# A change to a kernel

A Trainium2 kernel in raw Bass. Each change is traced through the code before it is run; then its result is given, and at the end why.

## The inputs

From the reference program:

~~~python
kernel_name = 'mk_flamingo_gated_d2_seqx_r2_d05e49'
~~~

The reference program's inputs, by name, type and shape:

~~~text
x: float32 [2, 2048, 512]
ctx_1024: float32 [2, 77, 512]
mask_BxS2_bf0: bool [2, 77]
g_xattn: float32 [2]
g_ffn: float32 [2]
L0_xattn_W: float32 [512, 512]
L0_xattn_b: float32 [512]
L0_ffn_w_up: float32 [2048, 512]
L0_ffn_w_down: float32 [512, 2048]
L1_xattn_Wq: float32 [512, 512]
L1_xattn_bq: float32 [512]
L1_xattn_Wkv: float32 [512, 1024]
L1_xattn_bkv: float32 [1024]
L1_xattn_Wout: float32 [512, 512]
L1_xattn_bout: float32 [512]
L1_ffn_gate_w: float32 [2048, 512]
L1_ffn_up_w: float32 [2048, 512]
L1_ffn_down_w: float32 [512, 2048]
L1_ffn_s_in: float32 [1]
L1_ffn_s_in_down: float32 [1]
~~~

## The kernel

This version passes the check below. Parts that the changes do not touch are left out, as marked.

~~~python
import numpy as np
import concourse.bass as bass
from concourse import mybir
from contextlib import ExitStack
F32, F16, BF16, F8 = mybir.dt.float32, mybir.dt.float16, mybir.dt.bfloat16, mybir.dt.float8e4
U8, U16, U32 = mybir.dt.uint8, mybir.dt.uint16, mybir.dt.uint32
ALU = mybir.AluOpType
ACT = mybir.ActivationFunctionType
AX = mybir.AxisListType
P = 128
B, S, D = 2, 2048, 512
M = 77
F = 2048
KD = D // P
KF = F // P
TILES = 4
T = TILES * P
GROUPS = B * S // T
HEADS, HD = 16, 32
HC = P // HD
NC = HEADS // HC
BLOCK = 16
PIECES = F * D // (P * F)
LN_EPS, RMS_EPS = 1e-5, 1e-8
FP4_MAX, FP8_MAX = 6.0, 448.0
SHRINK = 2.0 ** -14
ROUND8 = 1.5 * 2.0 ** 20
SLOT_UP, SLOT_DOWN = 0, KF
SLOT_SQ, SLOT_MS = KF + 2, KF + 3
SLOT_DOWN2 = [KF + 4 * (t + 1) for t in range(TILES)]
SLOT_NORM3 = SLOT_DOWN2[-1] + 1
SLOT_T3, SLOT_Q = SLOT_NORM3 + 1, SLOT_NORM3 + 2
SLOTS = SLOT_Q + NC + 1
SLOT_X4 = 8
TILE_AT = [9 + 7 * t for t in range(TILES)]
GU_AT = {TILE_AT[t] + n: 4 * t + n for t in range(TILES) for n in range(4)}
QUANT_PARTS = 5
QUANT_AT = {TILE_AT[t] + 4 + i: (t, q) for t in range(TILES) for i, q in enumerate(((0, 1, 2), (3, 4)))}
POST_AT = {TILE_AT[t] + (11 if t < TILES - 1 else 8): t for t in range(TILES)}
PREP_SLOTS = SLOT_NORM3
FP4_PIECES = [(n, i) for n in range(3) for i in range(PIECES)]
N_PARTS = QUANT_PARTS * len(FP4_PIECES)
PREP_AT = {s: [divmod(j, QUANT_PARTS) for j in range(N_PARTS * s // PREP_SLOTS, N_PARTS * (s + 1) // PREP_SLOTS)]
           for s in range(PREP_SLOTS)}
TURN_AT = {s: [m for m in range(2 * PIECES) if (m, QUANT_PARTS - 1) in PREP_AT[s]] for s in range(PREP_SLOTS)}
NORM1_AT = 2
START1 = (3, 4, 9, 10)
VAR2_AT = START1[-1] + 7
NORM2_AT = VAR2_AT + 2
T2_AT = [NORM2_AT + 1 + t for t in range(TILES)]
STEPS = max(TILES * NC + 10, T2_AT[-1] + 2)
DVE_STEPS = 128
RADD = bass.bass_isa.ReduceOp.add
RMAX = bass.bass_isa.ReduceOp.max
def build(nc, x, ctx_t, ctx_n, mask, gates, s_in_r, w0, w0_t, b0_c, w_up_t, w_dn_t, wq, bq_c, wkv, bk_c,
          bv_r, wout, bout_r, gate_w, up_w, down_w, out):
    with ExitStack() as ctx:
        def sb(name, shape, dt):
            return ctx.enter_context(nc.sbuf_tensor(name, shape, dt))
        w_up = sb("w_up", [P, KD, F], F8)
        w_dn = sb("w_dn", [P, KF, D], F8)
        w_gate = sb("w_gate", [P, KD, F], BF16)
        w_gup = sb("w_gup", [P, KD, F], BF16)
        w_down = sb("w_down", [P, KF, D], BF16)
        w_q = [sb(f"w_q{i}", [P, KD, D], F16) for i in range(2)]
        w_o = [sb(f"w_o{i}", [P, KD, D], F16) for i in range(2)]
        keys0 = [sb(f"keys0{i}", [P, KD, B, M], F16) for i in range(2)]
        vals0 = [sb(f"vals0{i}", [M, B, D], F16) for i in range(2)]
        keys1 = [sb(f"keys1{i}", [P, B, NC, HC, M], F16) for i in range(2)]
        vals1 = [sb(f"vals1{i}", [M, B, D], F16) for i in range(2)]
        row_one = sb("row_one", [P, P], F16)
# ... lines 72 to 75 left out
        ident = sb("ident", [P, P], F32)
        ident_b = sb("ident_b", [P, P], BF16)
        ones = sb("ones", [P, 1], F32)
        powers = sb("powers", [P, 2, TILES], F32)
        def cols(name, n):
            return sb(name, [P, n], F32)
# ... lines 82 to 100 left out
        def f32_at(at, n):
            return region[:, at:at + 2 * n].bitcast(F32)
        qt = [region[:, i * KD * T:(i + 1) * KD * T].rearrange("p (c t) -> p c t", c=NC) for i in range(2)]
        q32 = f32_at(2 * KD * T, 2 * T).rearrange("p (r t) -> p r t", r=2)
        at = 2 * KD * T + 4 * T
# ... lines 106 to 108 left out
        at = half + 2 * TILES * D
        p3 = f32_at(at, 2 * HC * M).rearrange("p (r h m) -> p r h m", r=2, h=HC)
        at += 4 * HC * M
        ot = [region[:, 2 * half - (2 - i) * D:2 * half - (1 - i) * D].rearrange("p (k t) -> p k t", k=KD)
# ... lines 113 to 126 left out
        rs3, rr3 = sb("rs3", [P, 2, HEADS], F32), cols("rr3", HEADS)
        hid = sb("hid", [P, F], F32)
        pair = sb("pair", [P, 2, F], F16)
        code, hq = pair[:, 0, :], pair[:, 1, :].bitcast(BF16)
        spare = pair[:, :, :].rearrange("p r f -> p (r f)").bitcast(F32)
        xqt = sb("xqt", [P, KD, T], BF16)
        hqt = sb("hqt", [P, KF, P], BF16)
        th = sb("th", [P, 2, D], F32)
        NB = F // BLOCK
        amax, sc, ex, sr = (cols(n, NB) for n in ("amax", "sc", "ex", "sr"))
        sc_b = sb("sc_b", [P, NB], BF16)
        kept = [w_down[:, 0:2, :].rearrange("p a d -> p (a d)")[:, 2 * NB * (m % 4):2 * NB * (m % 4 + 1)].bitcast(F32)
                if m < 4 else
                w_down[:, 2:4, :].rearrange("p a d -> p (a d)")[:, 2 * NB * (m % 4):2 * NB * (m % 4 + 1)].bitcast(F32)
                if m < 8 else
                hqt[:, :, :].rearrange("p a d -> p (a d)")[:, 2 * NB * (m % 4):2 * NB * (m % 4 + 1)].bitcast(F32)
                for m in range(len(FP4_PIECES))]
        piece_in = (hid[:, :], x3[:, :, :].rearrange("p t d -> p (t d)"))
        ct = xb[:, 0:2, :].rearrange("p a d -> p (a d)")[:, 0:KD * B * M].rearrange("p (k n) -> p k n", k=KD)
        et = g32[:, :, :].rearrange("p a d -> p (a d)")[:, 0:KD * B * M].rearrange("p (k n) -> p k n", k=KD)
        mask_b = xqt[0:1, 2, :].bitcast(U8)[:, 0:B * M].rearrange("p (b m) -> p b m", b=B)
        w0_s = stage_w[:, 0:2048].rearrange("p (k d) -> p k d", k=KD)
        w0t_s = stage_w[:, 2048:4096].rearrange("p (k d) -> p k d", k=KD)
        wkv_s = stage_w[:, 4096:8192].rearrange("p (k d) -> p k d", k=KD)
        hid_w = hid[:, :].rearrange("p (k d) -> p k d", k=KD)
        bank = [ctx.enter_context(nc.psum_tensor(f"bank{i}", [P, D], F32)) for i in range(8)]
        bank_b = [b[:, :].bitcast(BF16) for b in bank]
        names = ("pool_step pool_const dve_step dve_const loaded_small loaded_w0 loaded_kv loaded_q loaded_x "
                 "loaded_o loaded_up loaded_dn loaded_piece0 loaded_piece1 split ctx_psum ctx_done tern_part tern_done wsum_all "
                 "wmax_part wmax_all pe_passed dve_passed piece_read piece_codes wt_psum wt_done tanh_done").split()
        per = dict(xin=32, sdev=1, var1=1, var2=1, var3=1, var4=1, rstd1=1, rstd2=1, rstd3=1, rstd4=1,
                   xn1=4, xn2=4, xn3=4, tr1=4, tr2=4, tr3=4, xh1=4, xh2=4, xh3=4, xl1=4, xl2=4, xl3=4,
                   sc1=4, nm1=4, ex1=4, p1t=4, p1h=4, p1l=4, o1=4, x1=4,
                   up=16, g32=16, hh=16, hl=16, sq=15, acc=16, ssq=1, ms=1, rms=1, dn=4, x2=4,
                   qp=4, q32=4, qh=4, ql=4, sc3=16, nm3=16, p3=16, p3t=16, p3h=16,
                   p3l=16, o3=16, on3=4, ott=4, oth=4, otl=4, out3=4, x3=4,
                   xq=1, xqp=2, xqt=2, gu=16, th=16, hg=16, hid=16, hq=4, hqp=8, hqt=8, dn4=4,
                   out4=4, stored=32)
        sm = {n: ctx.enter_context(nc.semaphore("p_" + n)) for n in names}
        sg = {n: ctx.enter_context(nc.semaphore("g_" + n)) for n in per}
        def tile_at(n, lag):
            t, c = divmod(n - lag, NC)
            return t if c == NC - 1 and 0 <= t < TILES else None
        def tile1_at(n, lag):
            return START1.index(n - lag) if n - lag in START1 else None
        def want(eng, name, g, k=None):
            eng.wait_ge(sg[name], g * per[name] + (per[name] if k is None else k))
        x_g_ap = x.rearrange("b (g t p) d -> g b p t d", t=TILES // B, p=P)
        out_g_ap = out.rearrange("b (g t p) d -> g b p t d", t=TILES // B, p=P)
        block = ctx.enter_context(nc.Block())
        @block.sync
        def _(sp):
            def load(dst, src, name):
                sp.dma_start(dst, src).then_inc(sm[name], 16)
            def load_x(g):
                for b in range(B):
                    sp.dma_start(xin[:, 2 * b:2 * b + 2, :], x_g_ap[g, b]).then_inc(sg["xin"], 16)
            def chunks(w, k):
                return w.rearrange("(k p) d -> p k d", k=k)
            def load_piece(dst, n, i, m):
                name = f"loaded_piece{m % 2}"
                w = (gate_w, up_w, down_w)[n].rearrange("(p i) d -> p i d", i=BLOCK)
                if n < 2:
                    load(dst.rearrange("p (i d) -> p i d", i=4), w[:, 4 * i:4 * i + 4, :], name)
                else:
                    load(dst.rearrange("p (i d) -> p i d", i=BLOCK), w[:, :, i * P:(i + 1) * P], name)
# ... lines 193 to 209 left out
            sp.wait_ge(sm["split"], 2)
            for m, (n, i) in enumerate(FP4_PIECES):
                if m < 2:
                    sp.wait_ge(sm["ctx_done"], 3)
                else:
                    sp.wait_ge(sm["wmax_part"], m - 1)
                load_piece(piece_in[m % 2], n, i, m)
            for m, (n, i) in enumerate(FP4_PIECES):
                if m < 2:
                    sp.wait_ge(sm["wmax_part"], len(FP4_PIECES) - 1 + m)
# ... lines 220 to 224 left out
            def store(g):
                for b in range(B):
                    want(sp, "out4", g, 2 * b + 2)
                    sp.dma_start(out_g_ap[g, b], x3[:, 2 * b:2 * b + 2, :]).then_inc(sg["stored"], 16)
            with sp.Fori(0, GROUPS - 2) as g:
# ... lines 230 to 236 left out
        def _(pool):
# ... lines 238 to 247 left out
            def root(stage, g):
                want(pool, f"var{stage}", g)
                s = 1 if stage == 4 else 0
                eng.tensor_tensor(rstd[:, s, :], ve[:, s, :], powers[:, 0, :], ALU.pow).then_inc(sg[f"rstd{stage}"], 1)
            def norms12(g):
                root(1, g)
                want(pool, "var2", g)
                eng.tensor_tensor(sdev[:, :], mv[:, 0, :, 1], powers[:, 1, :], ALU.pow).then_inc(sg["sdev"], 1)
                root(2, g)
            def phase_b(g, s4):
                for f in range(KF):
                    want(pool, "hh", g, f + 1)
                    eng.tensor_tensor(ht[1][:, f, :], g32[:, f % 2, :], ht[0][:, f, :], ALU.subtract).then_inc(sg["hl"], 1)
                    if f:
                        want(pool, "sq", g, f)
                        want(pool, "acc", g, f)
                        eng.tensor_tensor(acc[:, :], acc[:, :], sq[:, :], ALU.add).then_inc(sg["acc"], 1)
                    if f == 0 and s4 is not None:
                        root(4, s4)
                want(pool, "ms", g)
                eng.tensor_tensor(rms[:, :], ms[:, :], powers[:, 1, :], ALU.pow).then_inc(sg["rms"], 1)
                root(3, g)
# ... lines 270 to 278 left out
        def _(act):
            eng = nc.scalar
            act.wait_ge(sm["loaded_small"], 5 * 16)
            eng.activation(tg[:, :], gate_in[:, :], ACT.Tanh).then_inc(sm["tanh_done"], 1)
            for i, name in enumerate(("loaded_up", "loaded_dn")):
                act.wait_ge(sm[name], 16)
                eng.activation(w_gate[:, :, :].rearrange("p k f -> p (k f)"), stage_w, ACT.Abs,
                               accum_out=wsum[:, i:i + 1]).then_inc(sm["tern_part"], 1)
            def x_hi(stage, g, t):
                want(act, f"tr{stage}", g, t + 1)
                eng.activation(xt[0][:, :, t * P:(t + 1) * P],
                               bank[t % 2][:, :].rearrange("p (k t) -> p k t", k=KD),
                               ACT.Copy).then_inc(sg[f"xh{stage}"], 1)
            def stage1(g, n):
                if (u := tile1_at(n, 1)) is not None:
                    x_hi(1, g, u)
                if (u := tile1_at(n, 3)) is not None:
                    want(act, "nm1", g, u + 1)
                    eng.activation(p1[:, u % 2, :], bank[u % 2][:, 0:M], ACT.Exp, bias=nm1[:, u:u + 1],
                                   accum_out=rs1[:, u:u + 1]).then_inc(sg["ex1"], 1)
                if (u := tile1_at(n, 4)) is not None:
                    want(act, "p1t", g, u + 1)
                    eng.activation(pt1[0][:, u % 2, :], bank[u % 2][0:M, P:2 * P], ACT.Copy).then_inc(sg["p1h"], 1)
                if n - 1 in T2_AT:
                    x_hi(2, g, T2_AT.index(n - 1))
            def up(g, f, first):
                want(act, "up", g, f + 1)
                if f >= 2:
                    want(act, "hl", g, f - 1)
                eng.activation(g32[:, f % 2, :], bank[f % 2][:, :], ACT.Gelu).then_inc(sg["g32"], 1)
                eng.activation(ht[0][:, f, :], bank[f % 2][:, :], ACT.Gelu).then_inc(sg["hh"], 1)
                want(act, "g32", g, f + 1)
                if f == 0:
                    if not first:
                        want(act, "ssq", g - 1)
                    eng.activation(acc[:, :], g32[:, 0, :], ACT.Square).then_inc(sg["acc"], 1)
                else:
                    if f >= 2:
                        want(act, "acc", g, f)
                    eng.activation(sq[:, :], g32[:, f % 2, :], ACT.Square).then_inc(sg["sq"], 1)
            def x4_t(g):
                for h in range(2):
                    want(act, "xqp", g, h + 1)
                    eng.activation(xqt[:, :, h * 2 * P:(h + 1) * 2 * P],
                                   bank_b[6 + h].rearrange("p (k t) -> p k t", k=KD), ACT.Copy).then_inc(sg["xqt"], 1)
            def tanh4(g, u):
                want(act, "gu", g, u + 1)
                if u >= 2:
                    want(act, "hid", g, u - 1)
                eng.activation(th[:, u % 2, :], bank[4][:, :], ACT.Tanh, scale=half_cg[:, :]).then_inc(sg["th"], 1)
            def post(g, t):
                for h in range(2):
                    want(act, "hqp", g, 2 * t + h + 1)
                    if t and not h:
                        want(act, "dn4", g, t)
                    eng.activation(hqt[:, 8 * h:8 * h + 8, :], bank_b[6].rearrange("p (k t) -> p k t", k=8),
                                   ACT.Copy).then_inc(sg["hqt"], 1)
            def query(g, c):
                want(act, "qp", g, c + 1)
                if c >= 2:
                    want(act, "ql", g, c - 1)
                eng.activation(q32[:, c % 2, :], bank[2 + c % 2][:, :], ACT.Identity,
                               bias=bq[:, c:c + 1]).then_inc(sg["q32"], 1)
                eng.activation(qt[0][:, c, :], bank[2 + c % 2][:, :], ACT.Identity,
                               bias=bq[:, c:c + 1]).then_inc(sg["qh"], 1)
            def attend(g, n):
                if 2 <= n <= TILES * NC + 1:
                    m = n - 2
                    want(act, "p3t", g, m + 1)
                    if m >= 2:
                        want(act, "o3", g, m - 1)
                    eng.activation(pt3[0][0:M, m % 2], bank[6 + m % 2][0:M, :].rearrange("p (h t) -> p h t", h=HC),
                                   ACT.Copy).then_inc(sg["p3h"], 1)
                if n < TILES * NC:
                    want(act, "nm3", g, n + 1)
                    if n >= 2:
                        want(act, "p3t", g, n - 1)
                    t, c = divmod(n, NC)
                    for j in range(HC):
                        h = HC * c + j
                        last = eng.activation(p3[:, n % 2, j, :], bank[4 + n % 2][:, j * M:(j + 1) * M], ACT.Exp,
                                              bias=nm3[:, n % 2, j:j + 1], accum_out=rs3[:, t % 2, h:h + 1])
                    last.then_inc(sg["p3"], 1)
                t = tile_at(n, 6)
                if t is not None:
                    want(act, "ott", g, t + 1)
                    if t:
                        want(act, "out3", g, t)
                    eng.activation(ot[0], bank[3][:, :].rearrange("p (k t) -> p k t", k=KD),
                                   ACT.Copy).then_inc(sg["oth"], 1)
            def turn(m):
                n, i = divmod(m, PIECES)
                for h in range(2):
                    act.wait_ge(sm["wt_psum"], 2 * m + h + 1)
                    c = 4 * i + 2 * h
                    eng.activation((w_gate, w_gup)[n][:, :, c * P:(c + 2) * P],
                                   bank_b[6 + h].rearrange("p (k t) -> p k t", k=KD), ACT.Copy).then_inc(sm["wt_done"], 1)
            def phase_a(g3, g1):
                for n in range(STEPS):
                    if g1 is not None:
                        stage1(g1, n)
                    if g3 is not None:
                        attend(g3, n)
            def phase_b(g, s4):
                for s in range(SLOTS):
                    if s < KF:
                        up(g, s, s4 is None)
                    if s == SLOT_T3:
                        for t in range(TILES):
                            x_hi(3, g, t)
                    if SLOT_Q <= s < SLOT_Q + NC:
                        query(g, s - SLOT_Q)
                    if s4 is None:
                        for m in TURN_AT.get(s, []):
                            turn(m)
                    else:
                        if s == SLOT_X4:
                            x4_t(s4)
                        if s in GU_AT:
                            tanh4(s4, GU_AT[s])
                        if s in POST_AT:
                            post(s4, POST_AT[s])
            phase_a(None, 0)
            phase_b(0, None)
            with act.Fori(0, GROUPS - 1) as g:
                phase_a(g, g + 1)
                phase_b(g + 1, g)
# ... lines 406 to 414 left out
        def _(dve):
            eng = nc.vector
            steps = [0, 0]
            def done(ins):
                steps[1] += 1
                ins.then_inc(sm["dve_step"], 1)
            def settle():
                dve.wait_ge(sm["dve_step"], steps[0] + steps[1])
            def split(hi, lo, src):
                done(eng.tensor_copy(hi, src))
                settle()
                done(eng.tensor_tensor(lo, src, hi, ALU.subtract))
# ... lines 427 to 441 left out
            settle()
            eng.memset(th[0:1, 0, 0:1], 0.0).then_inc(sm["ctx_done"], 1)
            dve.wait_ge(sm["ctx_psum"], 2)
            dve.wait_ge(sm["loaded_kv"], 5 * 16)
# ... lines 446 to 469 left out
            settle()
            eng.memset(th[0:1, 0, 0:1], 0.0).then_inc(sm["ctx_done"], 1)
            dve.wait_ge(sm["ctx_psum"], 3)
            for c in range(KD):
# ... lines 474 to 480 left out
            settle()
            eng.memset(th[0:1, 0, 0:1], 0.0).then_inc(sm["ctx_done"], 1)
            dve.wait_ge(sm["loaded_q"], 16)
            done(eng.tensor_copy(w_q[0][:, :, :], hid_w))
# ... lines 485 to 504 left out
            def tile_stats(stage, g, src, t):
                done(eng.bn_stats(stats[:, 1 if stage == 4 else 0, t, :], src[:, t, :]))
            def norm_stats(stage, g):
                s = 1 if stage == 4 else 0
                settle()
                dve.sem_inc(sm["dve_passed"])
                for t in range(TILES):
                    done(eng.bn_aggr(mv[:, s, t, :], stats[:, s, t, :]))
                settle()
                eng.tensor_scalar(ve[:, s, :], mv[:, s, :, 1], LN_EPS, None, ALU.add).then_inc(sg[f"var{stage}"], 1)
# ... lines 515 to 531 left out
            def x_lo(stage, g, t):
                want(dve, f"xh{stage}", g, t + 1)
                sl = slice(t * P, (t + 1) * P)
                eng.tensor_tensor(xt[1][:, :, sl], bank[t % 2][:, :].rearrange("p (k t) -> p k t", k=KD),
                                  xt[0][:, :, sl], ALU.subtract).then_inc(sg[f"xl{stage}"], 1)
# ... lines 537 to 573 left out
            def mean_square(g):
                want(dve, "ssq", g)
                eng.tensor_scalar(ms[:, :], bank[0][:, 0:TILES], 1.0 / F, None, ALU.mult).then_inc(sg["ms"], 1)
                want(dve, "rms", g)
                done(eng.tensor_scalar(rr2[:, :], rms[:, :], RMS_EPS, None, ALU.add))
                settle()
                done(eng.reciprocal(rr2[:, :], rr2[:, :]))
                settle()
                done(eng.tensor_scalar(rr2[:, :], rr2[:, :], tg[:, 2:3], None, ALU.mult))
                settle()
            def down2(g, t):
                want(dve, "dn", g, t + 1)
                eng.scalar_tensor_tensor(xb[:, t, :], bank[2 + t % 2][:, :], rr2[:, t:t + 1], xin[:, t, :],
                                         ALU.mult, ALU.add).then_inc(sg["x2"], 1)
            def quantise(kind, src, scale, gain, parts, last, piece=None):
# ... lines 589 to 606 left out
                if 0 in parts:
                    if piece is None:
                        done(eng.tensor_reduce(peak_view, by_block, AX.X, ALU.max, apply_absolute_value=True))
                        settle()
                    done(eng.tensor_scalar(sc[:, :], peaks, scale, FP8_MAX, ALU.mult, ALU.min))
                    settle()
                if 1 in parts:
                    done(eng.tensor_scalar(ex[:, :], sc[:, :], 2.0 ** -6, None, ALU.max))
                    settle()
                    done(eng.tensor_scalar(ex[:, :].bitcast(U32), ex[:, :].bitcast(U32), 0x7F800000, None,
# ... lines 617 to 621 left out
                    settle()
                    done(eng.tensor_scalar(sr[:, :], sc[:, :], 2.0 ** -9, None, ALU.max))
                    settle()
                    done(eng.reciprocal(sr[:, :], sr[:, :]))
# ... lines 626 to 631 left out
                if 3 in parts:
                    settle()
                    top = FP4_MAX * SHRINK
                    ins = eng.tensor_scalar(first, tops, top, -top, ALU.min, ALU.max)
                    if piece is not None:
                        ins.then_inc(sm["piece_read"], 1)
# ... lines 638 to 644 left out
                if 4 in parts:
                    settle()
                    if kind in "hd":
                        out = res if kind == "d" else hq.rearrange("p (j b) -> p j b", j=BLOCK)
                        eng.tensor_tensor(out, code.rearrange("p (j b) -> p j b", j=BLOCK),
                                          sc_b[:, :].unsqueeze(1).to_broadcast([P, BLOCK, NB]), ALU.mult).then_inc(last, 1)
                    else:
                        for t in range(4):
                            c3, h3 = (a[:, t * D:(t + 1) * D].rearrange("p (j b) -> p j b", j=BLOCK) for a in (code, hq))
                            s = sc_b[:, t * 32:(t + 1) * 32].unsqueeze(1).to_broadcast([P, BLOCK, 32])
                            ins = eng.tensor_tensor(h3, c3, s, ALU.mult)
                            if t == 3:
                                ins.then_inc(last, 1)
                            else:
                                done(ins)
            def x4(g):
                want(dve, "rstd4", g)
                for t in range(TILES):
                    done(eng.tensor_scalar(hid[:, t * D:(t + 1) * D].rearrange("p (j b) -> p b j", j=BLOCK),
                                           x3[:, t, :].rearrange("p (b j) -> p b j", j=BLOCK),
                                           mv[:, 1, t, 0:1], rstd[:, 1, t:t + 1], ALU.subtract, ALU.mult))
                settle()
            def hidden(g, u):
                n = u % 4
                want(dve, "th", g, u + 1)
                eng.scalar_tensor_tensor(th[:, u % 2, :], th[:, u % 2, :], 1.0, bank[4][:, :], ALU.add,
                                         ALU.mult).then_inc(sg["hg"], 1)
                want(dve, "hg", g, u + 1)
                eng.tensor_tensor(hid[:, n * D:(n + 1) * D], th[:, u % 2, :], bank[5][:, :], ALU.mult).then_inc(sg["hid"], 1)
            def quant4(g, t, parts):
                want(dve, "hid", g, 4 * t + 4)
                if QUANT_PARTS - 1 in parts:
                    if t:
                        want(dve, "hqp", g, 2 * t)
                    else:
                        want(dve, "xqp", g)
                quantise("h", hid[:, :], h_sc[:, :], h_g[:, :], parts, sg["hq"])
            def out4(g, t):
                want(dve, "dn4", g, t + 1)
                eng.scalar_tensor_tensor(x3[:, t, :], bank[7][:, :], kd[:, :], x3[:, t, :], ALU.mult,
                                         ALU.add).then_inc(sg["out4"], 1)
            def prepare(m, q):
                n, i = FP4_PIECES[m]
                if q == 0:
                    j = len(FP4_PIECES) + m
                    dve.wait_ge(sm[f"loaded_piece{m % 2}"], 16 * (j // 2 + 1))
                if q == QUANT_PARTS - 1 and 0 < m < 2 * PIECES:
                    dve.wait_ge(sm["wt_psum"], 2 * m)
                quantise("w" if n < 2 else "d", piece_in[m % 2], wsc[:, n:n + 1], wg[:, n:n + 1], [q],
                         sm["piece_codes"], m)
            def attend(g, n):
                t = tile_at(n, 5)
                if t is not None:
                    want(dve, "o3", g, NC * t + NC)
                    if t:
                        want(dve, "ott", g, t)
                    eng.tensor_tensor(on3[:, :].rearrange("p (h e) -> p h e", h=HEADS),
                                      bank[2][:, :].rearrange("p (h e) -> p h e", h=HEADS),
                                      rr3[:, :].unsqueeze(2).to_broadcast([P, HEADS, HD]),
                                      ALU.mult).then_inc(sg["on3"], 1)
                if n < TILES * NC:
                    want(dve, "sc3", g, n + 1)
                    eng.tensor_reduce(nm3[:, n % 2, :], bank[4 + n % 2][:, 0:HC * M].rearrange("p (h m) -> p h m", h=HC),
                                      AX.X, ALU.max, negate=True).then_inc(sg["nm3"], 1)
                if 3 <= n <= TILES * NC + 2:
                    m = n - 3
                    want(dve, "p3h", g, m + 1)
# ... lines 712 to 714 left out
                if t is not None:
                    want(dve, "p3", g, NC * t + NC)
                    done(eng.reciprocal(rr3[:, :], rs3[:, t % 2, :]))
                    settle()
# ... lines 719 to 732 left out
            def phase_a(g3, g1):
                for n in range(STEPS):
                    if g3 is not None:
                        attend(g3, n)
                    if g1 is not None:
                        stage1(g1, n)
            def stage4_in(g):
                norm_stats(4, g)
                x4(g)
                quantise("x", hid[:, :], x_sc[:, :], x_g[:, :], range(QUANT_PARTS), sg["xq"])
            def phase_b(g, s4):
                if s4 is not None:
                    stage4_in(s4)
                for s in range(SLOTS):
                    if s == SLOT_MS:
                        mean_square(g)
                    if s in SLOT_DOWN2:
                        t = SLOT_DOWN2.index(s)
                        down2(g, t)
                        want(dve, "x2", g, t + 1)
                        tile_stats(3, g, xb, t)
                        if t == TILES - 1:
                            norm_stats(3, g)
                    if s == SLOT_NORM3:
                        norm(3, g, xb)
                    if s == SLOT_T3:
                        for t in range(TILES):
                            x_lo(3, g, t)
                    if SLOT_Q < s <= SLOT_Q + NC:
                        c = s - SLOT_Q - 1
                        want(dve, "qh", g, c + 1)
                        eng.tensor_tensor(qt[1][:, c, :], q32[:, c % 2, :], qt[0][:, c, :],
                                          ALU.subtract).then_inc(sg["ql"], 1)
                    if s4 is None:
                        for m, q in PREP_AT.get(s, []):
                            prepare(m, q)
                    else:
                        if s in GU_AT:
                            hidden(s4, GU_AT[s])
                        if s in QUANT_AT:
                            t, q = QUANT_AT[s]
                            quant4(s4, t, q)
                        if s - 1 in POST_AT:
                            out4(s4, POST_AT[s - 1])
            for m, (n, i) in enumerate(FP4_PIECES):
                dve.wait_ge(sm[f"loaded_piece{m % 2}"], 16 * (m // 2 + 1))
                if n < 2:
                    eng.tensor_reduce(kept[m].rearrange("p (t b) -> p t b", t=4),
                                      piece_in[m % 2].rearrange("p (t b j) -> p t b j", t=4, j=BLOCK),
                                      AX.X, ALU.max, apply_absolute_value=True).then_inc(sm["wmax_part"], 1)
                else:
                    eng.tensor_reduce(kept[m], piece_in[m % 2].rearrange("p (j b) -> p b j", j=BLOCK),
                                      AX.X, ALU.max, apply_absolute_value=True).then_inc(sm["wmax_part"], 1)
            dve.wait_ge(sm["wmax_part"], len(FP4_PIECES))
            for m, (n, i) in enumerate(FP4_PIECES):
                done(eng.tensor_reduce(part[:, n, i:i + 1], kept[m], AX.X, ALU.max))
            settle()
            eng.tensor_reduce(wmax[:, :], part[:, :, :], AX.X, ALU.max).then_inc(sm["wmax_all"], 1)
            dve.wait_ge(sm["wsum_all"], 3)
            def scalar(out, a, b, op, c=None, op1=None):
                done(eng.tensor_scalar(out, a, b, c, op, op1) if op1 is not None else eng.tensor_scalar(out, a, b, None, op))
                settle()
            done(eng.reciprocal(wgl[:, :], red[:, 2:5]))
            settle()
            scalar(wgl[:, :], wgl[:, :], FP8_MAX * FP4_MAX, ALU.mult)
# ... lines 798 to 824 left out
            for u in range(4 * TILES):
                hidden(g, u)
                if u % 4 == 3:
                    quant4(g, u // 4, range(QUANT_PARTS))
                    if u > 4:
                        out4(g, u // 4 - 1)
            out4(g, TILES - 1)
        @block.tensor
        def _(pe):
            mm, tr = nc.tensor.matmul, nc.tensor.transpose
            def product(out, pairs):
                for n, (lhs, rhs) in enumerate(pairs):
                    last = mm(out, lhs, rhs, start=(n == 0), stop=(n == len(pairs) - 1))
                return last
# ... lines 839 to 857 left out
            def x_t(stage, g, t):
                want(pe, f"xn{stage}", g, t + 1)
                if t >= 2:
                    want(pe, *(("x1", g, t - 1) if stage == 1 else (f"xl{stage}", g, t - 1)))
                elif stage == 2:
                    want(pe, "x1", g, t + 3)
                elif stage == 3:
                    want(pe, *(("ms", g) if t == 0 else ("hh", g)))
                for k in range(KD):
                    last = tr(bank[t % 2][:, k * P:(k + 1) * P], xn[:, t, k * P:(k + 1) * P], ident[:, :])
                last.then_inc(sg[f"tr{stage}"], 1)
            def stage1(g, n):
                if (u := tile1_at(n, 2)) is not None:
# ... lines 871 to 878 left out
                if (u := tile1_at(n, 3)) is not None:
                    want(pe, "ex1", g, u + 1)
                    tr(bank[u % 2][0:M, P:2 * P], p1[:, u % 2, :], ident[:, :]).then_inc(sg["p1t"], 1)
                if (u := tile1_at(n, 5)) is not None:
                    b = u // 2
# ... lines 884 to 891 left out
            def up(g, f):
                if f < 2:
                    want(pe, "xl2", g)
                else:
                    want(pe, "hh", g, f - 1)
                pe.sem_inc(sm["pe_passed"])
                fs = slice(f * P, (f + 1) * P)
                product(bank[f % 2][:, :], [(w_up[:, k, fs], xt[i][:, k, :]) for k in range(KD)
                                            for i in range(2)]).then_inc(sg["up"], 1)
            def squares(g):
                want(pe, "acc", g)
                want(pe, "hh", g, 15)
                for t in range(TILES):
                    last = mm(bank[0][:, t:t + 1], acc[:, t * P:(t + 1) * P], ones[:, :], start=True, stop=True)
                last.then_inc(sg["ssq"], 1)
            def down(g, t, q, first):
                if q == 0:
                    want(pe, "hl", g)
                    if t >= 2:
                        want(pe, "x2", g, t - 1)
                    elif not first:
                        want(pe, *(("on3", g - 1) if t == 0 else ("x3", g - 1)))
                    pe.sem_inc(sm["pe_passed"])
                for f in range(4 * q, 4 * q + 4):
                    for i in range(2):
                        last = mm(bank[2 + t % 2][:, :], ht[i][:, f, t * P:(t + 1) * P], w_dn[:, f, :],
                                  start=(f == 0 and i == 0), stop=(f == KF - 1 and i == 1))
                if q == 3:
                    last.then_inc(sg["dn"], 1)
            def x4_t(g):
                want(pe, "xq", g)
                want(pe, "p3l", g)
                for h in range(2):
                    for k in range(KD):
                        for t in range(2):
                            last = tr(bank_b[6 + h][:, (2 * k + t) * P:(2 * k + t + 1) * P],
                                      hq[:, (2 * h + t) * D + k * P:(2 * h + t) * D + (k + 1) * P], ident_b[:, :])
                    last.then_inc(sg["xqp"], 1)
            def gate_up(g, u):
                t, n = divmod(u, 4)
                if u == 0:
                    want(pe, "xqt", g)
                    want(pe, "p3", g)
                else:
                    want(pe, "hid", g, u)
                sl, ns = slice(t * P, (t + 1) * P), slice(n * D, (n + 1) * D)
                for i, w in enumerate((w_gate, w_gup)):
                    last = product(bank[4 + i][:, :], [(xqt[:, k, sl], w[:, k, ns]) for k in range(KD)])
                last.then_inc(sg["gu"], 1)
            def post(g, t):
                want(pe, "hq", g, t + 1)
                for h in range(2):
                    if t or h:
                        want(pe, "hqt", g, 2 * t + h)
                    else:
                        want(pe, "xqt", g)
                    for k in range(8):
                        last = tr(bank_b[6][:, k * P:(k + 1) * P], hq[:, (8 * h + k) * P:(8 * h + k + 1) * P], ident_b[:, :])
                    last.then_inc(sg["hqp"], 1)
                want(pe, "hqt", g, 2 * t + 2)
                if t:
                    want(pe, "out4", g, t)
                product(bank[7][:, :], [(hqt[:, k, :], w_down[:, k, :]) for k in range(KF)]).then_inc(sg["dn4"], 1)
            def query(g, c):
                if c >= 2:
                    want(pe, "qh", g, c - 1)
                else:
                    want(pe, "x2", g, c + 3)
                cs = slice(c * P, (c + 1) * P)
                product(bank[2 + c % 2][:, :],
                        [pr for k in range(KD) for pr in ((w_q[0][:, k, cs], xt[0][:, k, :]),
                                                          (w_q[0][:, k, cs], xt[1][:, k, :]),
                                                          (w_q[1][:, k, cs], xt[0][:, k, :]))]).then_inc(sg["qp"], 1)
            def attend(g, n):
                if n < TILES * NC:
                    t, c = divmod(n, NC)
                    b = t // 2
                    if n == 0:
                        want(pe, "ql", g)
                    if n >= 2:
                        want(pe, "p3", g, n - 1)
                    else:
                        want(pe, "hid", g - 1)
                    sl = slice(t * P, (t + 1) * P)
                    k_hi, k_lo = (a[:, b, c].rearrange("p h m -> p (h m)") for a in keys1)
                    product(bank[4 + n % 2][:, 0:HC * M],
                            [(qt[0][:, c, sl], k_hi), (qt[0][:, c, sl], k_lo), (qt[1][:, c, sl], k_hi),
                             (row_one_b[:, :], mrow[:, b].rearrange("p h m -> p (h m)"))]).then_inc(sg["sc3"], 1)
                if 4 <= n <= TILES * NC + 3:
                    m = n - 4
                    t, c = divmod(m, NC)
                    b = t // 2
                    want(pe, "p3l", g, m + 1)
# ... lines 985 to 992 left out
                    last.then_inc(sg["o3"], 1)
                if 2 <= n <= TILES * NC + 1:
                    m = n - 2
                    want(pe, "p3", g, m + 1)
                    if m >= 2:
                        want(pe, "p3l", g, m - 1)
                    else:
                        want(pe, *(("hqt", g - 1) if m == 0 else ("out4", g - 1)))
                    for j in range(HC):
                        last = tr(bank[6 + m % 2][0:M, j * P:(j + 1) * P], p3[:, m % 2, j, :], ident[:, :])
                    last.then_inc(sg["p3t"], 1)
                t = tile_at(n, 6)
                if t is not None:
# ... lines 1006 to 1008 left out
                    for k in range(KD):
                        last = tr(bank[3][:, k * P:(k + 1) * P], on3[:, k * P:(k + 1) * P], ident[:, :])
                    last.then_inc(sg["ott"], 1)
                t = tile_at(n, 8)
# ... lines 1013 to 1019 left out
            def turn(m):
                pe.wait_ge(sm["piece_codes"], m + 1)
                for h in range(2):
                    if m:
                        pe.wait_ge(sm["wt_done"], 2 * m + h - 1)
                    for k in range(KD):
                        for t in range(2):
                            at = (2 * h + t) * D + k * P
                            last = tr(bank_b[6 + h][:, (2 * k + t) * P:(2 * k + t + 1) * P], hq[:, at:at + P], ident_b[:, :])
                    last.then_inc(sm["wt_psum"], 1)
            def phase_a(g3, g1):
                for n in range(STEPS):
                    if g3 is not None:
                        attend(g3, n)
                    if g1 is not None:
                        stage1(g1, n)
            def phase_b(g, s4):
                for s in range(SLOTS):
                    if s < SLOT_DOWN:
                        up(g, s)
                    elif s < SLOT_DOWN + 4 * TILES:
                        down(g, *divmod(s - SLOT_DOWN, 4), s4 is None)
                    if s == SLOT_SQ:
                        squares(g)
                    if s == SLOT_T3:
                        for t in range(TILES):
                            x_t(3, g, t)
                    if SLOT_Q <= s < SLOT_Q + NC:
                        if s == SLOT_Q:
                            want(pe, "xl3", g)
                        query(g, s - SLOT_Q)
                    if s4 is None:
                        for m in TURN_AT.get(s, []):
                            turn(m)
                    else:
                        if s == SLOT_X4:
                            x4_t(s4)
                        if s in GU_AT:
                            gate_up(s4, GU_AT[s])
                        if s in POST_AT:
                            post(s4, POST_AT[s])
            phase_a(None, 0)
            phase_b(0, None)
            pe.wait_ge(sm["piece_codes"], len(FP4_PIECES))
            pe.wait_ge(sm["wt_done"], 4 * PIECES)
            with pe.Fori(0, GROUPS - 1) as g:
                phase_a(g, g + 1)
                phase_b(g + 1, g)
            g = GROUPS - 1
            phase_a(g, None)
            x4_t(g)
            for u in range(4 * TILES):
                if u % 4 == 2 and u > 4:
                    post(g, u // 4 - 1)
                gate_up(g, u)
            post(g, TILES - 1)
def kernel(x, ctx_1024, mask_BxS2_bf0, g_xattn, g_ffn, L0_xattn_W, L0_xattn_b, L0_ffn_w_up, L0_ffn_w_down,
           L1_xattn_Wq, L1_xattn_bq, L1_xattn_Wkv, L1_xattn_bkv, L1_xattn_Wout, L1_xattn_bout,
           L1_ffn_gate_w, L1_ffn_up_w, L1_ffn_down_w, L1_ffn_s_in, L1_ffn_s_in_down):
    import concourse.bacc as bacc
    from concourse.bass_utils import run_bass_kernel_spmd
    def rows(a, n):
        return np.broadcast_to(a, (n,) + a.shape)
    def by_chunk(a):
        return a.reshape(KD, P).T
    ctx_1024 = np.asarray(ctx_1024)
    bkv = np.asarray(L1_xattn_bkv)
    arrays = dict(
        x=x, ctx_t=ctx_1024.transpose(2, 0, 1), ctx_n=ctx_1024.transpose(1, 0, 2),
        mask=np.asarray(mask_BxS2_bf0)[None],
        gates=rows(np.concatenate([np.asarray(g_xattn), np.asarray(g_ffn)]), P),
        s_in_r=rows(np.concatenate([np.asarray(L1_ffn_s_in), np.asarray(L1_ffn_s_in_down)]), P),
        w0=L0_xattn_W, w0_t=np.asarray(L0_xattn_W).T, b0_c=by_chunk(np.asarray(L0_xattn_b)),
        w_up_t=np.asarray(L0_ffn_w_up).T, w_dn_t=np.asarray(L0_ffn_w_down).T,
        wq=L1_xattn_Wq, bq_c=by_chunk(np.asarray(L1_xattn_bq)),
        wkv=L1_xattn_Wkv, bk_c=by_chunk(bkv[:D]), bv_r=rows(bkv[D:], M),
        wout=L1_xattn_Wout, bout_r=rows(np.asarray(L1_xattn_bout), 2),
        gate_w=L1_ffn_gate_w, up_w=L1_ffn_up_w, down_w=np.asarray(L1_ffn_down_w).T)
    nc = bacc.Bacc("TRN2", target_bir_lowering=False, num_devices=1)
    ins, args = {}, {}
    for name, a in arrays.items():
        a = np.ascontiguousarray(a)
        ins[f"in_{name}"] = a
        args[name] = nc.dram_tensor(f"in_{name}", a.shape, mybir.dt.from_np(a.dtype), kind="ExternalInput").ap()
    out = nc.dram_tensor("out_x", (B, S, D), F32, kind="ExternalOutput").ap()
    build(nc, **args, out=out)
    return run_bass_kernel_spmd(nc, [ins], core_ids=[0]).results[0]["out_x"]
~~~

## The check

Each version is built for the chip and then run in the instruction-level simulator with its race detector on. The run must end, and the outputs must be finite and agree with the reference within bounds. A version can fail by a data race, a semaphore race, a deadlock, NaN or inf, wrong values, a read of memory that it has not written, or a refusal by the build. The simulator fills memory that was never written with NaN and refuses most reads of bytes that still belong to an earlier tile.

## Change 1, to the kernel above

~~~diff
--- before.py
+++ after.py
@@ -160,7 +160,7 @@
                    up=16, g32=16, hh=16, hl=16, sq=15, acc=16, ssq=1, ms=1, rms=1, dn=4, x2=4,
                    qp=4, q32=4, qh=4, ql=4, sc3=16, nm3=16, p3=16, p3t=16, p3h=16,
                    p3l=16, o3=16, on3=4, ott=4, oth=4, otl=4, out3=4, x3=4,
-                   xq=1, xqp=2, xqt=2, gu=16, th=16, hg=16, hid=16, hq=4, hqp=8, hqt=8, dn4=4,
+                   xq=1, xqp=2, xqt=2, gu=16, th=16, gate=16, hg=16, hid=16, hq=4, hqp=8, hqt=8, dn4=4,
                    out4=4, stored=32)
         sm = {n: ctx.enter_context(nc.semaphore("p_" + n)) for n in names}
         sg = {n: ctx.enter_context(nc.semaphore("g_" + n)) for n in per}
@@ -322,7 +322,7 @@
                     eng.activation(xqt[:, :, h * 2 * P:(h + 1) * 2 * P],
                                    bank_b[6 + h].rearrange("p (k t) -> p k t", k=KD), ACT.Copy).then_inc(sg["xqt"], 1)
             def tanh4(g, u):
-                want(act, "gu", g, u + 1)
+                want(act, "gate", g, u + 1)
                 if u >= 2:
                     want(act, "hid", g, u - 1)
                 eng.activation(th[:, u % 2, :], bank[4][:, :], ACT.Tanh, scale=half_cg[:, :]).then_inc(sg["th"], 1)
@@ -331,7 +331,7 @@
                     want(act, "hqp", g, 2 * t + h + 1)
                     if t and not h:
                         want(act, "dn4", g, t)
-                    eng.activation(hqt[:, 8 * h:8 * h + 8, :], bank_b[6].rearrange("p (k t) -> p k t", k=8),
+                    eng.activation(hqt[:, 8 * h:8 * h + 8, :], bank_b[6 + h].rearrange("p (k t) -> p k t", k=8),
                                    ACT.Copy).then_inc(sg["hqt"], 1)
             def query(g, c):
                 want(act, "qp", g, c + 1)
@@ -670,6 +670,7 @@
                 eng.scalar_tensor_tensor(th[:, u % 2, :], th[:, u % 2, :], 1.0, bank[4][:, :], ALU.add,
                                          ALU.mult).then_inc(sg["hg"], 1)
                 want(dve, "hg", g, u + 1)
+                want(dve, "gu", g, u + 1)
                 eng.tensor_tensor(hid[:, n * D:(n + 1) * D], th[:, u % 2, :], bank[5][:, :], ALU.mult).then_inc(sg["hid"], 1)
             def quant4(g, t, parts):
                 want(dve, "hid", g, 4 * t + 4)
@@ -772,8 +773,8 @@
                         if s in QUANT_AT:
                             t, q = QUANT_AT[s]
                             quant4(s4, t, q)
-                        if s - 1 in POST_AT:
-                            out4(s4, POST_AT[s - 1])
+                        if s - 2 in POST_AT:
+                            out4(s4, POST_AT[s - 2])
             for m, (n, i) in enumerate(FP4_PIECES):
                 dve.wait_ge(sm[f"loaded_piece{m % 2}"], 16 * (m // 2 + 1))
                 if n < 2:
@@ -929,28 +930,24 @@
                     last.then_inc(sg["xqp"], 1)
             def gate_up(g, u):
                 t, n = divmod(u, 4)
-                if u == 0:
-                    want(pe, "xqt", g)
-                    want(pe, "p3", g)
-                else:
-                    want(pe, "hid", g, u)
                 sl, ns = slice(t * P, (t + 1) * P), slice(n * D, (n + 1) * D)
-                for i, w in enumerate((w_gate, w_gup)):
+                for i, (w, read) in enumerate(((w_gate, "hg"), (w_gup, "hid"))):
+                    if u:
+                        want(pe, read, g, u)
+                    elif i == 0:
+                        want(pe, "xqt", g)
+                        want(pe, "p3", g)
                     last = product(bank[4 + i][:, :], [(xqt[:, k, sl], w[:, k, ns]) for k in range(KD)])
-                last.then_inc(sg["gu"], 1)
-            def post(g, t):
+                    last.then_inc(sg["gate" if i == 0 else "gu"], 1)
+            def turn4(g, t):
                 want(pe, "hq", g, t + 1)
+                want(pe, *(("out4", g, t) if t else ("xqt", g)))
                 for h in range(2):
-                    if t or h:
-                        want(pe, "hqt", g, 2 * t + h)
-                    else:
-                        want(pe, "xqt", g)
                     for k in range(8):
-                        last = tr(bank_b[6][:, k * P:(k + 1) * P], hq[:, (8 * h + k) * P:(8 * h + k + 1) * P], ident_b[:, :])
+                        last = tr(bank_b[6 + h][:, k * P:(k + 1) * P], hq[:, (8 * h + k) * P:(8 * h + k + 1) * P], ident_b[:, :])
                     last.then_inc(sg["hqp"], 1)
+            def down4(g, t):
                 want(pe, "hqt", g, 2 * t + 2)
-                if t:
-                    want(pe, "out4", g, t)
                 product(bank[7][:, :], [(hqt[:, k, :], w_down[:, k, :]) for k in range(KF)]).then_inc(sg["dn4"], 1)
             def query(g, c):
                 if c >= 2:
@@ -1057,7 +1054,9 @@
                         if s in GU_AT:
                             gate_up(s4, GU_AT[s])
                         if s in POST_AT:
-                            post(s4, POST_AT[s])
+                            turn4(s4, POST_AT[s])
+                        if s - 1 in POST_AT:
+                            down4(s4, POST_AT[s - 1])
             phase_a(None, 0)
             phase_b(0, None)
             pe.wait_ge(sm["piece_codes"], len(FP4_PIECES))
@@ -1070,9 +1069,11 @@
             x4_t(g)
             for u in range(4 * TILES):
                 if u % 4 == 2 and u > 4:
-                    post(g, u // 4 - 1)
+                    turn4(g, u // 4 - 1)
+                    down4(g, u // 4 - 1)
                 gate_up(g, u)
-            post(g, TILES - 1)
+            turn4(g, TILES - 1)
+            down4(g, TILES - 1)
 def kernel(x, ctx_1024, mask_BxS2_bf0, g_xattn, g_ffn, L0_xattn_W, L0_xattn_b, L0_ffn_w_up, L0_ffn_w_down,
            L1_xattn_Wq, L1_xattn_bq, L1_xattn_Wkv, L1_xattn_bkv, L1_xattn_Wout, L1_xattn_bout,
            L1_ffn_gate_w, L1_ffn_up_w, L1_ffn_down_w, L1_ffn_s_in, L1_ffn_s_in_down):
~~~

### Trace

1. The hunks in order.
 - `per`: adds `gate=16`, so a new semaphore `sg["gate"]`.
 - `tanh4`: waits on `gate` instead of `gu` before it reads bank 4.
 - `post` (ACT): reads `bank_b[6 + h]`, so banks 6 and 7, not bank 6 twice.
 - `hidden` (DVE): adds `want(dve, "gu", g, u + 1)` before the read of bank 5.
 - DVE `phase_b`: `out4` runs at `s - 2 in POST_AT`, not `s - 1`.
 - PE `gate_up`: waits per bank (`hg` for bank 4, `hid` for bank 5), increments `gate` and `gu`.
 - PE `post` becomes `turn4` (transposes into banks 6, 7) and `down4` (bank 7).
 - PE `phase_b`: `turn4` at `POST_AT`, `down4` one slot later.
 - PE tail: `turn4` and `down4` in place of `post`.

2. Bank 4 and the new name `gate`. Who increments it? `last.then_inc(sg["gate" if i == 0 else "gu"], 1)` gives one `gate` and one `gu` for each u, 16 of each per group, matching `gate=16` and `gu=16`. For u=0, `tanh4` waits `gate >= 16g + 1`, met by the matmul that ends bank 4. For u=1, PE waits `hg >= 16g + 1`, which `hidden(0)` posts on the instruction that reads bank 4; that instruction itself waited on `th`, so the ACT read of bank 4 is finished too. For u=15 it waits `hg >= 16g + 15`, posted by `hidden(14)`. Closed by those two waits.

3. Bank 5. May PE write it while DVE reads it? For u>0 the second product waits `want(pe, "hid", g, u)`, posted by the `tensor_tensor` that reads bank 5 for u-1. DVE reads bank 5 only after `want(dve, "gu", g, u + 1)`. For u=0 the `xqt` and `p3` waits are made at i=0, ahead of both products on the same PE queue; `p3` at 16 covers both score banks. While DVE reads bank 5, PE may write bank 4; the Trainium skill's PSUM page says that different banks run clean. Closed.

4. Does the earlier start of the gate product harm `th`? `tanh4` for u>=2 still waits `hid >= 16g + u - 1`, so slot `u % 2` has been consumed by `hidden(u-2)`. Closed by that line.

5. Banks 6 and 7 in `turn4`. At t=0 it waits `xqt` in full, so ACT has read both transposes of x4. At t=1 it waits `out4 >= 4g + 1`, so DVE has read bank 7 of tile 0. Bank 6 of tile 0 was read by ACT before `down4(0)` passed `want(pe, "hqt", g, 2)`, which precedes `turn4(1)` on PE. Within one tile, `down4` writes bank 7 after `hqt >= 8g + 2t + 2`, so ACT has read the second half there. `hqt` in SBUF is guarded by ACT's `want(act, "dn4", g, t)`. `hq` is guarded by DVE's `want(dve, "hqp", g, 2 * t)`, and `hqp` still rises by two a tile. Each half fits: 8 × 128 bf16 elements are 2048 bytes, one bank. Closed.

6. The slot arithmetic of the loops. KF = 16 and NC = 4. `SLOT_DOWN2` = [20, 24, 28, 32], `SLOT_NORM3` = 33, `SLOT_T3` = 34, `SLOT_Q` = 35, `SLOTS` = 35 + 4 + 1 = 40. `TILE_AT` = [9, 16, 23, 30]. `POST_AT` has keys 20, 27, 34 (each plus 11) and 38 (30 plus 8).
 PE `turn4` runs at 20, 27, 34, 38 and `down4` at 21, 28, 35, 39; all are below 40.
 DVE `out4` with `s - 2 in POST_AT` would run at 22, 29, 36 and 40. Does `for s in range(SLOTS)` reach 40? It ends at 39. Before the change the last one was at 39, inside the range. The diff leaves `SLOTS` and `POST_AT` alone.

7. Is the missing `out4(s4, 3)` issued elsewhere? The only other printed calls stand in the tail after the loop: `out4(g, u // 4 - 1)` and `out4(g, TILES - 1)`, for the last group. So for each group handled in the loop body, `sg["out4"]` rises by 3 instead of 4, and tile 3 of `x3` never receives its feed-forward term.

8. Who needs the fourth increment? `store(0)` on SP: for b=1, `want(sp, "out4", g, 2 * b + 2)` asks for `out4 >= 4`. The count after loop trip 0, that is `phase_b(1, 0)`, is 3.
 On PE, trip 1 runs `phase_a(1, 2)`. In `attend(1, 3)`, m = 1, and the wait is `want(pe, *(("hqt", g - 1) if m == 0 else ("out4", g - 1)))`, which asks for 0·4 + 4 = 4. The count is 3.

9. Can DVE raise it later? The next `out4` lies in `phase_b(2, 1)` at slot 22, after DVE's `phase_a(1, 2)`. There, at n = 4 with m = 1, DVE waits `want(dve, "p3h", g, 2)`. ACT posts that `p3h` only after `want(act, "p3t", g, 2)`, and PE posts that `p3t` only after the `out4` wait. The cycle is closed: PE waits for DVE, DVE for ACT, ACT for PE. SP waits beside them for the same value.

10. Does trip 0 itself get through? `turn4` at slot 38 waits `out4 >= 3`, posted by DVE at slot 36; that needs `dn4` of tile 2 from PE slot 35, which comes earlier. For t=1, slot 27 on PE needs `out4` from DVE slot 22, which needs `down4` at slot 21. The order holds, so trip 0 ends. For group -1, the `out4` wait of trip 0's `attend(0, 3)` asks for 0, which holds.

11. Could another fault come first? An unordered reuse of bank 7 would need PE to pass the wait it is stuck on. Tile 3 of group 0 is not stored, since that store waits for the fourth count, so wrong values do not leave the chip. The left-out lines of the SP loop and of `attend` cannot add an `out4` increment to a place on DVE before this wait without being a further change, and the diff has none.

12. Forecast: the banks and the new semaphore hold. The moved `out4` falls at slot 40 of a loop that ends at 39, on every schedule; in trip 1 PE waits for `out4 >= 4` with 3 posted, and the engines wait on each other for ever. A hang is expected before any output can be compared.

Verdict before the run: it deadlocks (chance of passing: 2 in 100).

### Result

The version deadlocked.

~~~text
DeadlockException: Deadlock detected!
simulate(): machine quiescent with 18 timeline(s) still parked — deadlock:
  Core 0: DVE waits for PE, PE waits for DVE.
  The program has branches, so an instruction said to be still to come may never run.
  Core 0: DVE is stuck at I-2168 (TensorReduce, kernel.py:708): g_sc3 (Sem174) is 20 and must be >= 21. PE I-4014 (Matmult, ker
~~~

## Trying a fix

Steps 6 to 8 found it. DVE's `g_sc3` of 20, needing 21, is 16 + 4: PE stopped in `attend(1, 3)`, so DVE stops before step 9's `p3h`. PE's wait is cut off. A repair must give `out4(s4, 3)` slot 40; extending `SLOTS` keeps every placement.

~~~diff
--- before.py
+++ after.py
@@ -31,5 +31,5 @@
 SLOT_NORM3 = SLOT_DOWN2[-1] + 1
 SLOT_T3, SLOT_Q = SLOT_NORM3 + 1, SLOT_NORM3 + 2
-SLOTS = SLOT_Q + NC + 1
+SLOTS = SLOT_Q + NC + 2
 SLOT_X4 = 8
 TILE_AT = [9 + 7 * t for t in range(TILES)]
~~~

With `SLOTS` at 41, slot 40 on DVE issues the fourth `out4` of each loop group, after `down4` at PE slot 39 and `post` at ACT slot 38. PE and ACT find nothing at slot 40, nor does the first `phase_b`. The remaining risk is a fault hidden behind the hang: the tail, whose ACT and first DVE lines are partly left out, or a race over banks 6 and 7. The printed waits order both. Chance of passing: 91 in 100.

The patched version passed the check.

The pass confirms that the missing slot was the whole fault: with 41 slots each loop group issues its fourth `out4`, and the banks and the tail hold in the simulator (the patched version was not run on a chip). The patch cures the fault and takes back no line of the change; it adds one pass to each slot loop, empty but for that call. The try is too strict in saying that a repair must give the call slot 40: a call of `out4(s4, 3)` after DVE's slot loop would post the same count. No other printed place shows the slip: `down4` ends at 39.

## Why change 1 failed

A call tied to slot s + 2 is issued only if the loop's range reaches s + 2; this follows from `for s in range(SLOTS)` and the keys of `POST_AT`. Before the change the last `out4` stood at slot 39, inside the range. A chip would hang too: the waits cannot be met, and the Trainium skill's page on hangs lists unsatisfiable semaphore waits as a cause.

The trace in hindsight. The forecast was right. Step 6 decided it, and step 8 found the starved PE wait. Step 9 is false in where DVE stops: "at n = 4 with m = 1, DVE waits `want(dve, "p3h", g, 2)`". In `attend` the `sc3` wait for n = 4 stands before that one and is not met. So its cycle through ACT, "DVE for ACT, ACT for PE", is not the reported one: DVE and PE wait on each other directly. Step 8's SP wait leans on a call of `store` in left-out lines, but the PE half stands on printed code. The pass of the patched version supports the bank arguments of steps 2 to 5, in the simulator only.

To carry over. When a call is delayed by a slot in a software-pipelined loop, compute the last index at which it fires and compare it with the loop's range, then find who waits for the lost increment.
